# Small constant loads and their waits placed later in the projection and feed-forward stages, and a different attention unit whose mask is added on the tensor engine

A Trainium2 kernel in raw Bass, reviewed for correctness before it was run.

## The reference

~~~python
import numpy as np
import jax
import jax.numpy as jnp
def _softmax(x, axis=-1):
    return jax.nn.softmax(x, axis=axis)
def _gelu(x):
    return jax.nn.gelu(x, approximate=True)
def _silu(x):
    return jax.nn.silu(x)
def _sigmoid(x):
    return jax.nn.sigmoid(x)
def _layernorm(x, axis=-1, eps=1e-05):
    m = jnp.mean(x, axis=axis, keepdims=True)
    v = jnp.var(x, axis=axis, keepdims=True)
    return (x - m) / jnp.sqrt(v + eps)
def _scatter_add(tgt, idx, src, axis=0):
    return tgt.at[idx].add(src)
def _segment_sum(src, seg, n):
    return jax.ops.segment_sum(src, seg, n)
kernel_name = 'mk_cond_seq_d2_seqx_r2_c2df9b'
def setup_inputs(seed: int=0):
    np.random.seed(seed)
    _w = jnp.asarray
    def _rec_inputs():
        import jax
        import jax.numpy as jnp
        _rk = jax.random.key(seed)
        x = -0.000125 + 0.9999 * jax.random.normal(jax.random.fold_in(_rk, 1), (4, 1024, 512), jnp.float32)
        _lenS = 1024 - jax.random.randint(jax.random.fold_in(_rk, 7), (4,), 0, max(1, 1024 // 4) + 1, jnp.int32)
        _lenS2 = 1024 - jax.random.randint(jax.random.fold_in(_rk, 8), (4,), 0, max(1, 1024 // 4) + 1, jnp.int32)
        condB_safetyscore = -0.927215 + 0.920279 * jax.random.normal(jax.random.fold_in(_rk, 11), (4,), jnp.float32)
        itok_B_34_63 = jax.random.randint(jax.random.fold_in(_rk, 13), (4,), 34, 64, jnp.int32)
        fside_Bx16xSxS_0 = -1.47943e-05 + 1.00017 * jax.random.normal(jax.random.fold_in(_rk, 14), (4, 16, 1024, 1024), jnp.float32)
        _validS = jnp.arange(1024)[None, :] < _lenS[:, None]
        _validS2 = jnp.arange(1024)[None, :] < _lenS2[:, None]
        _causal = jnp.tril(jnp.ones((1024, 1024), dtype=bool))
        mask_Bx1xSxS_bk0 = jnp.logical_not(jnp.broadcast_to(_validS[:, None, None, :], (4, 1, 1024, 1024)))
        return (x, condB_safetyscore, itok_B_34_63, fside_Bx16xSxS_0, mask_Bx1xSxS_bk0)
    x, condB_safetyscore, itok_B_34_63, fside_Bx16xSxS_0, mask_Bx1xSxS_bk0 = _rec_inputs()
    def _L0_cond_setup():
        import jax, jax.numpy as jnp
        import numpy as np
        TEMPERATURE = 1.0
        ACT_THRESHOLD = 0.1
        MAX_ACT = 1.0
        SAFETY_KNOB = 1.0
        EPS = 1e-08
        def gram_schmidt(X):
            r = X.shape[1]
            Q = X
            for i in range(r):
                q = Q[:, i]
                q = q / (jnp.linalg.norm(q) + EPS)
                Q = Q.at[:, i].set(q)
                coeffs = q @ Q[:, i + 1:]
                Q = Q.at[:, i + 1:].add(-jnp.outer(q, coeffs))
            return Q
        key = jax.random.key(seed)
        ks = jax.random.split(key, 8)
        B, S, D, R = (8, 2048, 512, 32)
        init_std = 0.02
        return {'hidden_states': jax.random.normal(ks[0], (B, S, D), jnp.float32), 'safety_score': jax.random.normal(ks[1], (B,), jnp.float32), 'U': jax.random.normal(ks[2], (D, R), jnp.float32) * init_std, 'V': jax.random.normal(ks[3], (D, R), jnp.float32) * init_std, 'safety_bias': jnp.zeros((D,), jnp.float32), 'gate_w1': jax.random.normal(ks[4], (D // 4, D), jnp.float32) * (1.0 / np.sqrt(D)), 'gate_b1': jnp.zeros((D // 4,), jnp.float32), 'gate_w2': jax.random.normal(ks[5], (1, D // 4), jnp.float32) * (1.0 / np.sqrt(D // 4)), 'gate_b2': jnp.zeros((1,), jnp.float32), 'resp_w': jax.random.normal(ks[6], (D, R), jnp.float32) * (1.0 / np.sqrt(R)), 'resp_b': jnp.zeros((D,), jnp.float32)}
    _L0_cond_all = _L0_cond_setup()
    _L0_cond_in = {k: v for k, v in _L0_cond_all.items() if k in ('U', 'V', 'safety_bias', 'gate_w1', 'gate_b1', 'gate_w2', 'gate_b2', 'resp_w', 'resp_b')}
    del _L0_cond_all
    def _L1_cond_setup():
        import jax, jax.numpy as jnp
        import numpy as np
        import math
        D_MODEL = 512
        N_HEAD = 16
        HEAD_DIM = D_MODEL // N_HEAD
        D_FF = 2048
        NUM_STEPS = 100.0
        RESCALE = 4000.0
        EPS = 1e-05
        def _sin_emb(t):
            half = D_MODEL // 2
            x = t.astype(jnp.float32) / NUM_STEPS * RESCALE
            freqs = jnp.exp(jnp.arange(half, dtype=jnp.float32) * (-math.log(10000.0) / (half - 1)))
            e = x[:, None] * freqs[None, :]
            return jnp.concatenate([jnp.sin(e), jnp.cos(e)], axis=-1)
        def _ln(x):
            m = jnp.mean(x, axis=-1, keepdims=True)
            v = jnp.var(x, axis=-1, keepdims=True)
            return (x - m) / jnp.sqrt(v + EPS)
        def _gelu2(x):
            return x * jax.nn.sigmoid(1.702 * x)
        key = jax.random.key(seed)
        ks = jax.random.split(key, 24)
        B, S, D, F = (4, 256, D_MODEL, D_FF)
        std = 0.02
        inp = {'src': jax.random.normal(ks[0], (B, S, D), dtype=jnp.float32), 'src_mask': jax.random.randint(ks[1], (B, 1, S, S), 0, 2).astype(bool), 'timestep': jax.random.randint(ks[2], (B,), 0, 100, dtype=jnp.int32), 'attention_bias': jax.random.normal(ks[3], (B, N_HEAD, S, S), dtype=jnp.float32), 'W_ada': jax.random.normal(ks[4], (D, 2 * D), dtype=jnp.float32) * std, 'b_ada': jnp.zeros((2 * D,), dtype=jnp.float32), 'Wq': jax.random.normal(ks[5], (D, D), dtype=jnp.float32) * std, 'bq': jnp.zeros((D,), dtype=jnp.float32), 'Wk': jax.random.normal(ks[6], (D, D), dtype=jnp.float32) * std, 'bk': jnp.zeros((D,), dtype=jnp.float32), 'Wv': jax.random.normal(ks[7], (D, D), dtype=jnp.float32) * std, 'bv': jnp.zeros((D,), dtype=jnp.float32), 'Wo': jax.random.normal(ks[8], (D, D), dtype=jnp.float32) * std, 'bo': jnp.zeros((D,), dtype=jnp.float32), 'W1': jax.random.normal(ks[9], (D, F), dtype=jnp.float32) * std, 'b1': jnp.zeros((F,), dtype=jnp.float32), 'W2': jax.random.normal(ks[10], (F, D), dtype=jnp.float32) * std, 'b2': jnp.zeros((D,), dtype=jnp.float32), 'g2': jnp.ones((D,), dtype=jnp.float32), 'beta2': jnp.zeros((D,), dtype=jnp.float32)}
        return inp
    _L1_cond_all = _L1_cond_setup()
    _L1_cond_in = {k: v for k, v in _L1_cond_all.items() if k in ('W_ada', 'b_ada', 'Wq', 'bq', 'Wk', 'bk', 'Wv', 'bv', 'Wo', 'bo', 'W1', 'b1', 'W2', 'b2', 'g2', 'beta2')}
    del _L1_cond_all
    return {'x': x, 'condB_safetyscore': condB_safetyscore, 'itok_B_34_63': itok_B_34_63, 'fside_Bx16xSxS_0': fside_Bx16xSxS_0, 'mask_Bx1xSxS_bk0': mask_Bx1xSxS_bk0, 'L0_cond_U': _L0_cond_in['U'], 'L0_cond_V': _L0_cond_in['V'], 'L0_cond_safety_bias': _L0_cond_in['safety_bias'], 'L0_cond_gate_w1': _L0_cond_in['gate_w1'], 'L0_cond_gate_b1': _L0_cond_in['gate_b1'], 'L0_cond_gate_w2': _L0_cond_in['gate_w2'], 'L0_cond_gate_b2': _L0_cond_in['gate_b2'], 'L0_cond_resp_w': _L0_cond_in['resp_w'], 'L0_cond_resp_b': _L0_cond_in['resp_b'], 'L1_cond_W_ada': _L1_cond_in['W_ada'], 'L1_cond_b_ada': _L1_cond_in['b_ada'], 'L1_cond_Wq': _L1_cond_in['Wq'], 'L1_cond_bq': _L1_cond_in['bq'], 'L1_cond_Wk': _L1_cond_in['Wk'], 'L1_cond_bk': _L1_cond_in['bk'], 'L1_cond_Wv': _L1_cond_in['Wv'], 'L1_cond_bv': _L1_cond_in['bv'], 'L1_cond_Wo': _L1_cond_in['Wo'], 'L1_cond_bo': _L1_cond_in['bo'], 'L1_cond_W1': _L1_cond_in['W1'], 'L1_cond_b1': _L1_cond_in['b1'], 'L1_cond_W2': _L1_cond_in['W2'], 'L1_cond_b2': _L1_cond_in['b2'], 'L1_cond_g2': _L1_cond_in['g2'], 'L1_cond_beta2': _L1_cond_in['beta2']}
def reference(x, condB_safetyscore, itok_B_34_63, fside_Bx16xSxS_0, mask_Bx1xSxS_bk0, L0_cond_U, L0_cond_V, L0_cond_safety_bias, L0_cond_gate_w1, L0_cond_gate_b1, L0_cond_gate_w2, L0_cond_gate_b2, L0_cond_resp_w, L0_cond_resp_b, L1_cond_W_ada, L1_cond_b_ada, L1_cond_Wq, L1_cond_bq, L1_cond_Wk, L1_cond_bk, L1_cond_Wv, L1_cond_bv, L1_cond_Wo, L1_cond_bo, L1_cond_W1, L1_cond_b1, L1_cond_W2, L1_cond_b2, L1_cond_g2, L1_cond_beta2):
    import jax
    import jax.numpy as jnp
    def _L0_cond_ref(hidden_states, safety_score, U, V, safety_bias, gate_w1, gate_b1, gate_w2, gate_b2, resp_w, resp_b):
        import jax, jax.numpy as jnp
        import numpy as np
        TEMPERATURE = 1.0
        ACT_THRESHOLD = 0.1
        MAX_ACT = 1.0
        SAFETY_KNOB = 1.0
        EPS = 1e-08
        def gram_schmidt(X):
            r = X.shape[1]
            Q = X
            for i in range(r):
                q = Q[:, i]
                q = q / (jnp.linalg.norm(q) + EPS)
                Q = Q.at[:, i].set(q)
                coeffs = q @ Q[:, i + 1:]
                Q = Q.at[:, i + 1:].add(-jnp.outer(q, coeffs))
            return Q
        R = resp_w.shape[1]
        U_o = gram_schmidt(U)
        V_o = gram_schmidt(V)
        basis = U_o @ V_o.T
        pooled = hidden_states.mean(axis=1)
        h1 = jax.nn.relu(pooled @ gate_w1.T + gate_b1)
        base_act = jax.nn.sigmoid(h1 @ gate_w2.T + gate_b2)
        mod = jax.nn.sigmoid(safety_score[:, None] / TEMPERATURE)
        knob = jnp.clip(jnp.asarray(SAFETY_KNOB, hidden_states.dtype), ACT_THRESHOLD, MAX_ACT)
        strength = (base_act * mod * knob)[:, None, :]
        proj = hidden_states @ basis
        feats = proj @ basis.T[:, :R]
        response = feats @ resp_w.T + resp_b + safety_bias
        return hidden_states + strength * response
    def _L1_cond_ref(src, src_mask, timestep, attention_bias, W_ada, b_ada, Wq, bq, Wk, bk, Wv, bv, Wo, bo, W1, b1, W2, b2, g2, beta2):
        import jax, jax.numpy as jnp
        import numpy as np
        import math
        D_MODEL = 512
        N_HEAD = 16
        HEAD_DIM = D_MODEL // N_HEAD
        D_FF = 2048
        NUM_STEPS = 100.0
        RESCALE = 4000.0
        EPS = 1e-05
        def _sin_emb(t):
            half = D_MODEL // 2
            x = t.astype(jnp.float32) / NUM_STEPS * RESCALE
            freqs = jnp.exp(jnp.arange(half, dtype=jnp.float32) * (-math.log(10000.0) / (half - 1)))
            e = x[:, None] * freqs[None, :]
            return jnp.concatenate([jnp.sin(e), jnp.cos(e)], axis=-1)
        def _ln(x):
            m = jnp.mean(x, axis=-1, keepdims=True)
            v = jnp.var(x, axis=-1, keepdims=True)
            return (x - m) / jnp.sqrt(v + EPS)
        def _gelu2(x):
            return x * jax.nn.sigmoid(1.702 * x)
        B, S, D = src.shape
        emb = jax.nn.silu(_sin_emb(timestep)) @ W_ada + b_ada
        scale, shift = jnp.split(emb[:, None, :], 2, axis=-1)
        x = _ln(src) * (1.0 + scale) + shift
        q = (x @ Wq + bq).reshape(B, S, N_HEAD, HEAD_DIM).transpose(0, 2, 1, 3)
        k = (x @ Wk + bk).reshape(B, S, N_HEAD, HEAD_DIM).transpose(0, 2, 1, 3)
        v = (x @ Wv + bv).reshape(B, S, N_HEAD, HEAD_DIM).transpose(0, 2, 1, 3)
        scores = jnp.einsum('bhqd,bhkd->bhqk', q / math.sqrt(HEAD_DIM), k)
        scores = scores + attention_bias
        scores = jnp.where(src_mask, -jnp.inf, scores.astype(jnp.float32))
        probs = jax.nn.softmax(scores, axis=-1).astype(v.dtype)
        ctx = jnp.einsum('bhqk,bhkd->bhqd', probs, v)
        ctx = ctx.transpose(0, 2, 1, 3).reshape(B, S, D)
        x = x + (ctx @ Wo + bo)
        h = _ln(x) * g2 + beta2
        ff = _gelu2(h @ W1 + b1) @ W2 + b2
        return x + ff
    x = _L0_cond_ref(x, condB_safetyscore, L0_cond_U, L0_cond_V, L0_cond_safety_bias, L0_cond_gate_w1, L0_cond_gate_b1, L0_cond_gate_w2, L0_cond_gate_b2, L0_cond_resp_w, L0_cond_resp_b)
    x = _L1_cond_ref(x, mask_Bx1xSxS_bk0, itok_B_34_63, fside_Bx16xSxS_0, L1_cond_W_ada, L1_cond_b_ada, L1_cond_Wq, L1_cond_bq, L1_cond_Wk, L1_cond_bk, L1_cond_Wv, L1_cond_bv, L1_cond_Wo, L1_cond_bo, L1_cond_W1, L1_cond_b1, L1_cond_W2, L1_cond_b2, L1_cond_g2, L1_cond_beta2)
    return x
_drawn_inputs = setup_inputs
def setup_inputs(seed=0):
    import zlib
    import numpy as np
    out = dict(_drawn_inputs(seed))
    spreads = {'L0_cond_safety_bias': (0.0, 0.462),
     'L0_cond_gate_b1': (0.0, 0.8),
     'L0_cond_resp_b': (0.0, 0.424),
     'L1_cond_b_ada': (0.0, 0.1),
     'L1_cond_bq': (0.0, 0.8),
     'L1_cond_bk': (0.0, 0.8),
     'L1_cond_bv': (0.0, 0.1),
     'L1_cond_bo': (0.0, 0.1),
     'L1_cond_b1': (0.0, 0.1),
     'L1_cond_b2': (0.0, 0.1),
     'L1_cond_g2': (1.0, 0.2),
     'L1_cond_beta2': (0.0, 0.335)}
    factors = {'condB_safetyscore': 2.926,
     'fside_Bx16xSxS_0': 6.36,
     'L0_cond_V': 8.0,
     'L0_cond_gate_w1': 8.0,
     'L0_cond_gate_w2': 8.0,
     'L1_cond_Wq': 8.0,
     'L1_cond_Wk': 8.0}
    for name, (base, spread) in spreads.items():
        noise = np.random.default_rng([zlib.crc32(name.encode()), seed]).standard_normal(out[name].shape)
        drawn = base * np.exp(spread * noise) if base else spread * noise
        out[name] = jnp.asarray(drawn.astype(out[name].dtype))
    for name, factor in factors.items():
        out[name] = (out[name] * factor).astype(out[name].dtype)
    return out
~~~

## The kernel before

This version passed the check below.

Parts that the change does not touch are left out, as marked.

~~~python
import math
from contextlib import ExitStack
import numpy as np
import concourse.bass as bass
from concourse import mybir
F32 = mybir.dt.float32
F32R = mybir.dt.float32r
BF16 = mybir.dt.bfloat16
I32 = mybir.dt.int32
U8 = mybir.dt.uint8
ALU = mybir.AluOpType
ACT = mybir.ActivationFunctionType
P = 128
B, S, D, H = 4, 1024, 512, 16
HD = D // H
R = 32
FF = 2048
KC = D // P
FC = FF // P
TB = 512
NT = TB // P
NBLK = B * S // TB
HG = 4
NG = B * H // HG
NQT = S // P
NKC = S // P
QP = 2 * P
NQP = S // QP
UQ = HG * QP // P
UG = NQP * UQ
NBIAS = 16
NPROB = 4
SCORES_AHEAD = 3
BIASED_AHEAD = 3
EXP_AHEAD = 2
PE_MASKS = (7,)
ACT_BOTH = (3,)
MASKED = -1.0e30
HUGE = 3.0e38
LN_EPS = 1e-5
CW = 3 * D + 4
RING = 4
ROUND = 12582912.0
TWO_PI = (6.28125, 0.0019340515136718750, float(2 * math.pi - 6.28125 - 0.0019340515136718750))
PI_MAX = 3.1415925
def at_least(eng, sem, value):
    if isinstance(value, int) and value <= 0:
        return
    eng.wait_ge(sem, value)
def carried(eng, sem):
    eng.wait_ge(sem, 1)
def counted(eng, value):
    return value if isinstance(value, int) else eng.to_reg(value)
# ... lines 54 to 61 left out
class Scope:
    def __init__(self, nc, ctx, prefix):
        self.nc, self.ctx, self.prefix, self.taken = nc, ctx, prefix, []
    def sb(self, name, shape, dt=F32):
        return self.ctx.enter_context(self.nc.sbuf_tensor(self.prefix + name, shape, dt))
    def ps(self, name, shape):
        return self.ctx.enter_context(self.nc.psum_tensor(self.prefix + name, shape, F32))
    def sem(self, name):
        self.taken.append(self.nc.alloc_semaphore(self.prefix + name))
# ... lines 71 to 76 left out
def conditioning(nc, io, keep, scratch):
    with ExitStack() as ctx:
# ... lines 79 to 145 left out
        def _(sp):
            for half, w in enumerate((io["L0_cond_U"], io["L0_cond_V"])):
                sp.dma_start(uv[:, :, half * R:(half + 1) * R], w.rearrange("(c p) r -> p c r", p=P)).then_inc(uv_in, 16)
            sp.dma_start(tok[:, :], io["itok_B_34_63"].partition_broadcast(P)).then_inc(tok_in, 16)
            sp.dma_start(freq[:, :], io["freq"]).then_inc(freq_in, 16)
            sp.dma_start(wada[:, :, :], io["L1_cond_W_ada"].rearrange("(c p) n -> p c n", p=P)).then_inc(ada_in, 16)
            sp.dma_start(bada[:, :], io["L1_cond_b_ada"].partition_broadcast(P)).then_inc(bada_in, 16)
            sp.dma_start(rw[:, :, :], io["L0_cond_resp_w"].rearrange("(c p) r -> p c r", p=P)).then_inc(rw_in, 16)
            sp.dma_start(w1[:, :], io["L0_cond_gate_w1"]).then_inc(w1_in, 16)
            sp.dma_start(gw2[:, :], io["L0_cond_gate_w2"].rearrange("o p -> p o")).then_inc(gate_in, 16)
            sp.dma_start(gb1[:, :], io["L0_cond_gate_b1"].rearrange("(p o) -> p o", o=1)).then_inc(gate_in, 16)
            sp.dma_start(gb2[:, :], io["L0_cond_gate_b2"].partition_broadcast(P)).then_inc(gate_in, 16)
            sp.dma_start(safety[:, :], io["condB_safetyscore"].partition_broadcast(P)).then_inc(gate_in, 16)
            sp.dma_start(rbias[:, 0, :], io["L0_cond_resp_b"].partition_broadcast(P)).then_inc(rb_in, 16)
            sp.dma_start(rbias[:, 1, :], io["L0_cond_safety_bias"].partition_broadcast(P)).then_inc(rb_in, 16)
            for b in range(B):
                if b >= 2:
# ... lines 163 to 286 left out
        def _(act):
# ... lines 288 to 292 left out
            for i in range(R):
# ... lines 294 to 297 left out
                act.wait_ge(dot_set, i + 1)
                act.activation(coef[:, 0:1], dot[:, 0:1], ACT.Copy, scale=later[:, i:i + 1]).then_inc(later_dot, 1)
                if 1 <= i <= 2 * B:
                    b, half = divmod(i - 1, 2)
                    act.wait_ge(ada_ps, i)
                    act.activation(cond[:, b, half * D:(half + 1) * D], p_ada[(i - 1) % 2][:, :], ACT.Copy).then_inc(ada_out, 1)
                if i == 10:
                    act.wait_ge(w1t_ps, 1)
                    act.activation(w1t[:, :, :], p_w1[:, :].rearrange("p (c n) -> p c n", c=KC), ACT.Copy).then_inc(w1t_set, 1)
                if i == 11:
                    act.wait_ge(rw_ps, 1)
                    act.activation(keep["rw"][:, :], p_rw[:, :], ACT.Copy).then_inc(rw_hi, 1)
                if i in (14, 18, 22, 26):
                    b = (i - 14) // 4
                    act.wait_ge(sum_ps, b + 1)
                    act.activation(sums[0:1, b, :], p_sum[b % 2][0:1, :], ACT.Copy).then_inc(sum_set, 1)
                if i == 28:
                    act.wait_ge(pooled_ps, 1)
                    act.activation(pooled[:, :], p_small[:, 0:KC * B], ACT.Copy).then_inc(pooled_set, 1)
                if i == 30:
                    act.wait_ge(hid_ps, 1)
                    act.wait_ge(gate_in, 64)
                    act.activation(hid[:, :], p_small[:, 32:32 + B], ACT.Relu, bias=gb1[:, :], scale=1.0 / S).then_inc(hid_set, 1)
            act.wait_ge(gate_ps, 1)
            act.activation(gate[:, 0, :], p_small[:, 64:64 + B], ACT.Sigmoid, bias=gb2[:, :]).then_inc(gate_set, 1)
# ... lines 323 to 373 left out
def projections(nc, io, keep, scratch):
    with ExitStack() as ctx:
# ... lines 376 to 390 left out
        cond = k.sb("cond", [P, CW])
        bias_v = k.sb("bias_v", [P, D])
        bias_o = k.sb("bias_o", [P, D])
        bias_qk = k.sb("bias_qk", [P, 2, KC])
        mask8 = k.sb("mask8", [P, 2, S], U8)
        maskb = k.sb("maskb", [P, 2, S], BF16)
# ... lines 397 to 400 left out
        xm_bank = p_t + p_resp
        x_in, cond_in, bias_in = k.sem("x_in"), k.sem("cond_in"), k.sem("bias_in")
        mask_in, mask_out = k.sems("mask_in", 2), k.sems("mask_out", 2)
        qk_out, v_out, xo_out = k.sems("qk_out", RING), k.sems("v_out", 2), k.sem("xo_out")
        xt_ps, xt_set, feat_ps, feat_hi, feat_set, resp_ps = (k.sem(n) for n in ("xt_ps", "xt_set", "feat_ps", "feat_hi", "feat_set", "resp_ps"))
        xs_set, y_set, bn_set, stats_set, eps_set, rstd_set = (k.sem(n) for n in ("xs_set", "y_set", "bn_set", "stats_set", "eps_set", "rstd_set"))
        ln_set, scaled_set, xm_set, xo_set, xmt_ps, hi_set, lo_set = (
            k.sem(n) for n in ("ln_set", "scaled_set", "xm_set", "xo_set", "xmt_ps", "hi_set", "lo_set"))
        out_ps, qk_act, qk_lo, v_set, bq_set, mask_set = (k.sem(n) for n in ("out_ps", "qk_act", "qk_lo", "v_set", "bq_set", "mask_set"))
        ctx.callback(k.close)
        block = ctx.enter_context(nc.Block())
        NQK = 2 * KC
        NOUT = NQK + NT
        NMASK = B * NQT // NBLK
        scale = 1.0 / math.sqrt(HD)
        x_blk = io["x"].rearrange("b (n t p) d -> (b n) p t d", t=NT, p=P)
        xo_blk = scratch["xo"].rearrange("(n t p) d -> n p t d", t=NT, p=P)
        mask_blk = io["mask_Bx1xSxS_bk0"].rearrange("b o (t p) k -> (b o t) p k", p=P)
        parts = [scratch[n].rearrange("(m g) s r n -> m g s r n", g=KC) for n in ("q", "k")]
        v_blk = scratch["v"].rearrange("(m g) p t c -> m t p g c", g=KC)
        def slots(eng, prologue, slot):
            prologue(0)
            slot(0, False)
            with eng.Fori(1, NBLK - 1) as m:
                slot(m, False)
            slot(NBLK - 1, True)
        @block.sync
        def _(sp):
            sp.dma_start(bias_v[:, :], io["L1_cond_bv"].partition_broadcast(P)).then_inc(bias_in, 16)
            sp.dma_start(bias_o[:, :], io["L1_cond_bo"].partition_broadcast(P)).then_inc(bias_in, 16)
            sp.dma_start(bias_qk[:, 0, :], io["L1_cond_bq"].rearrange("(c p) -> p c", p=P)).then_inc(bias_in, 16)
            sp.dma_start(bias_qk[:, 1, :], io["L1_cond_bk"].rearrange("(c p) -> p c", p=P)).then_inc(bias_in, 16)
            def load(n):
                at_least(sp, y_set, NT * n)
                sp.dma_start(x[:, :, :], x_blk[n]).then_inc(x_in, 16)
            def load_cond(n, b):
                at_least(sp, xm_set, NT * n)
                sp.dma_start(cond[:, :], scratch["cond"][b].partition_broadcast(P)).then_inc(cond_in, 16)
            def store_xo(n):
                sp.wait_ge(xo_set, NT * (n + 1))
                sp.dma_start(xo_blk[n], xo[:, :, :]).then_inc(xo_out, 16)
            def slot(m, last):
                for i in range(NQK):
                    side, g = divmod(i, KC)
                    sp.wait_ge(qk_act, NQK * m + i + 1)
                    sp.dma_start(parts[side][m, g, 0], out_hi[:, i % RING, :].bitcast(F32)).then_inc(qk_out[i % RING], 16)
                    sp.wait_ge(qk_lo, NQK * m + i + 1)
                    sp.dma_start(parts[side][m, g, 1], out_lo[:, i % RING, :].bitcast(F32)).then_inc(qk_out[i % RING], 16)
                more = not last and not (isinstance(m, int) and m == NBLK - 2)
                if more:
                    load(m + 2)
                for t in range(NT):
                    sp.wait_ge(v_set, NT * m + t + 1)
                    sp.dma_start(v_blk[m, t], v[:, t % 2, :].rearrange("p (g c) -> p g c", g=KC)).then_inc(v_out[t % 2], 16)
                if more:
                    load_cond(m + 2, (m + 2) // 2)
                if not last:
                    store_xo(m + 1)
            load(0)
            load_cond(0, 0)
            load(1)
            load_cond(1, 0)
            store_xo(0)
            slot(0, False)
            with sp.Fori(1, NBLK - 2) as m:
                slot(m, False)
            slot(NBLK - 2, False)
            slot(NBLK - 1, True)
            for i in range(RING):
                sp.wait_ge(qk_out[i], 32 * NBLK * NQK // RING)
            for i in range(2):
                sp.wait_ge(v_out[i], 16 * NBLK * NT // 2)
            sp.wait_ge(xo_out, 16 * NBLK)
        @block.gpsimd
        def _(pool):
            pool.wait_ge(bias_in, 64)
            def residual(n):
                at_least(pool, xo_out, 16 * n)
                for t in range(NT):
                    pool.wait_ge(xm_set, NT * n + t + 1)
                    pool.tensor_tensor(xo[:, t, :], y[:, t, :], bias_o[:, :], ALU.add).then_inc(xo_set, 1)
            def front(n):
                pool.wait_ge(cond_in, 16 * (n + 1))
                pool.wait_ge(x_in, 16 * (n + 1))
                pool.wait_ge(xt_ps, KC * (n + 1))
                for t in range(NT):
                    pool.tensor_tensor(x[:, t, :], x[:, t, :], cond[:, 2 * D:3 * D], ALU.add).then_inc(xs_set, 1)
                for t in range(NT):
                    pool.wait_ge(stats_set, NT * n + t + 1)
                    pool.tensor_tensor(rstd[:, t, 0:1], meanvar[:, t, 1:2], keep["eps"][:, :], ALU.add).then_inc(eps_set, 1)
                    pool.wait_ge(eps_set, NT * n + t + 1)
                    pool.tensor_tensor(rstd[:, t, 1:2], rstd[:, t, 0:1], keep["neghalf"][:, :], ALU.pow).then_inc(rstd_set, 1)
                residual(n)
            front(0)
            front(1)
# ... lines 496 to 569 left out
                for i in range(NOUT):
                    output(m, i)
                    if last:
                        continue
                    if i == 0:
                        for c in range(KC):
                            transpose_x(m + 1, c)
                    if i == 1:
                        features(m + 1)
                    if 2 <= i < 2 + NT:
                        response(m + 1, i - 2)
                    if i == NOUT - 2:
                        for c in range(KC):
                            transpose_xm(m + 1, c)
            slots(pe, front, slot)
        @block.scalar
        def _(act):
            act.wait_ge(bias_in, 64)
            act.activation(bias_qk[:, 0, :], bias_qk[:, 0, :], ACT.Copy, scale=scale).then_inc(bq_set, 1)
            act.wait_ge(bq_set, 1)
            def mask_tile(m, i):
                buf = i % 2
                act.wait_ge(mask_in[buf], 16 * (NMASK // 2 * m + i // 2 + 1))
                at_least(act, mask_out[buf], 16 * (NMASK // 2 * m + i // 2))
                act.activation(maskb[:, buf, :], mask8[:, buf, :], ACT.Copy, scale=MASKED).then_inc(mask_set, 1)
                act.wait_ge(mask_set, NMASK * m + i + 1)
                act.dma_start(scratch["mask"][NMASK * m + i], maskb[:, buf, :]).then_inc(mask_out[buf], 16)
                if not (isinstance(m, int) and m == NBLK - 1 and i >= NMASK - 2):
                    act.dma_start(mask8[:, buf, :], mask_blk[NMASK * m + i + 2]).then_inc(mask_in[buf], 16)
            for i in range(2):
                act.dma_start(mask8[:, i, :], mask_blk[i]).then_inc(mask_in[i], 16)
            def empty_xt(n, c):
                act.wait_ge(xt_ps, KC * n + c + 1)
                at_least(act, feat_ps, n)
                act.activation(xt[:, c, :], p_t[c % 2][:, :], ACT.Copy).then_inc(xt_set, 1)
            def high(n, c):
                act.wait_ge(xmt_ps, KC * n + c + 1)
                at_least(act, out_ps, NOUT * n)
                act.activation(xm_hi[:, c, :], xm_bank[c][:, :], ACT.Copy).then_inc(hi_set, 1)
            def front(n):
                for c in range(KC):
                    empty_xt(n, c)
                for c in range(KC):
                    high(n, c)
            def slot(m, last):
                for i in range(NOUT):
                    if i < NQK:
                        side, j = divmod(i, KC)
                        r = i % RING
                        act.wait_ge(out_ps, NOUT * m + i + 1)
                        at_least(act, qk_out[r], 32 * (NQK // RING * m + i // RING))
                        bias = bias_qk[:, side, j:j + 1]
                        act.activation(out_f[:, r, :], p_out[i % 3][:, :], ACT.Identity, bias=bias, scale=(scale, 1.0)[side])
                        act.activation(out_hi[:, r, :], p_out[i % 3][:, :], ACT.Identity, bias=bias, scale=(scale, 1.0)[side]).then_inc(qk_act, 1)
                    if i == 0 and not last:
                        for c in range(KC):
                            empty_xt(m + 1, c)
                    if 4 <= i < 4 + NMASK:
                        mask_tile(m, i - 4)
                if not last:
                    for c in range(KC):
                        high(m + 1, c)
            slots(act, front, slot)
            for buf in range(2):
                act.wait_ge(mask_out[buf], 16 * NBLK * NMASK // 2)
        @block.vector
        def _(dve):
            dve.wait_ge(bias_in, 64)
            def cut_features(n):
                dve.wait_ge(feat_ps, n + 1)
                at_least(dve, resp_ps, NT * n)
                dve.tensor_copy(feat[:, :], p_feat[:, :]).then_inc(feat_hi, 1)
                dve.wait_ge(feat_hi, n + 1)
                low = slice(2 * R, 4 * R)
                dve.tensor_tensor(feat[low, :], p_feat[low, :], feat[low, :].bitcast(F32), ALU.subtract).then_inc(feat_set, 1)
            def condition(n, t):
                tile = NT * n + t + 1
                dve.wait_ge(resp_ps, tile)
                dve.wait_ge(xs_set, tile)
                if t == 0:
                    at_least(dve, xmt_ps, KC * n)
                    at_least(dve, xo_set, NT * n)
                dve.scalar_tensor_tensor(y[:, t, :], p_resp[t % 2][:, :], cond[:, 3 * D:3 * D + 1], x[:, t, :],
                                         ALU.mult, ALU.add).then_inc(y_set, 1)
                dve.wait_ge(y_set, tile)
# ... lines 655 to 661 left out
                dve.wait_ge(stats_set, tile)
                dve.tensor_scalar(y[:, t, :], y[:, t, :], meanvar[:, t, 0:1], rstd[:, t, 1:2], ALU.subtract, ALU.mult).then_inc(ln_set, 1)
                dve.wait_ge(ln_set, tile)
                dve.tensor_tensor(y[:, t, :], y[:, t, :], cond[:, 0:D], ALU.mult).then_inc(scaled_set, 1)
                dve.wait_ge(scaled_set, tile)
                dve.tensor_tensor(y[:, t, :], y[:, t, :], cond[:, D:2 * D], ALU.add).then_inc(xm_set, 1)
            def low(n, c):
                dve.wait_ge(hi_set, KC * n + c + 1)
                dve.tensor_tensor(xm_lo[:, c, :], xm_bank[c][:, :], xm_hi[:, c, :].bitcast(F32), ALU.subtract).then_inc(lo_set, 1)
            def front(n):
                cut_features(n)
                for t in range(NT):
                    condition(n, t)
                for t in range(NT):
                    modulate(n, t)
                for c in range(KC):
                    low(n, c)
            def slot(m, last):
                for i in range(NOUT):
                    if i < NQK:
                        dve.wait_ge(qk_act, NQK * m + i + 1)
                        r = i % RING
                        dve.tensor_tensor(out_lo[:, r, :], out_f[:, r, :], out_hi[:, r, :].bitcast(F32), ALU.subtract).then_inc(qk_lo, 1)
                    else:
                        t = i - NQK
                        dve.wait_ge(out_ps, NOUT * m + i + 1)
                        at_least(dve, v_out[t % 2], 16 * (NT // 2 * m + t // 2))
                        dve.tensor_tensor(v[:, t % 2, :], p_out[i % 3][:, :], bias_v[:, :], ALU.add).then_inc(v_set, 1)
                    if last:
                        continue
                    if i == 1:
                        cut_features(m + 1)
                    if 2 <= i < 2 + NT:
                        condition(m + 1, i - 2)
                    if 4 <= i < 4 + NT:
# ... lines 697 to 701 left out
def attention(nc, io, keep, scratch):
    with ExitStack() as ctx:
# ... lines 704 to 720 left out
        p_ctx, p_rec = p_pair[:, 0:QP], p_pair[:, QP:2 * QP]
        bias_in, q_in, key_in, mask_in = k.sems("bias_in", NBIAS), k.sems("q_in", 2), k.sems("key_in", HG), k.sems("mask_in", NQT)
        half_ps, tb_act = k.sem("half_ps"), k.sem("tb_act")
        val_in, ctx_out, key_set = k.sems("val_in", 2), k.sems("ctx_out", 2), k.sem("key_set")
# ... lines 725 to 730 left out
        VALUES_AT = ((0,), (1,), (2,), (3, 4), (5,), (6,), (7,), ())
# ... lines 732 to 734 left out
        QUARTERS = [slice(s * HD, (s + 1) * HD) for s in range(4)]
        Q_PARTS, KEY_PARTS = (0, 0, 1, 1), (0, 1, 0, 1)
        FREE_AT = 5
        KEY_AT = UG - 6
# ... lines 739 to 743 left out
        def masked_before(j):
            return sum(i % UQ not in PE_MASKS for i in range(j))
        def second_halves(g, j, by_scalar):
            def counts(i):
# ... lines 748 to 760 left out
        def _(sp):
# ... lines 762 to 774 left out
            def group(b, i, masks):
                g = HG * b + i
                very_first = isinstance(g, int) and g == 0
                for j in range(UG):
# ... lines 779 to 786 left out
                    at_least(sp, prob_set, UG * g + j - NBIAS + 1)
                    sp.dma_start(bias[:, j % NBIAS, :], bias_u[HG * g + h, 2 * u + t]).then_inc(bias_in[j % NBIAS], 16)
                    if very_first and j == 0:
                        load_mask(b, i, u)
# ... lines 791 to 798 left out
        def _(pool):
            def group(g, first, last):
                for j in range(UG):
                    u, h, t = unit(j)
                    if j % UQ in PE_MASKS:
                        continue
                    if j % UQ == 0:
                        pool.wait_ge(mask_in[2 * u], 16 * (g // HG + 1))
                        pool.wait_ge(mask_in[2 * u + 1], 16 * (g // HG + 1))
                    buf = j % NBIAS
                    pool.wait_ge(bias_in[buf], 16 * (UG // NBIAS * g + j // NBIAS + 1))
                    pool.tensor_tensor(bias[:, buf, :], bias[:, buf, :], mask[:, 2 * u + t, :], ALU.add).then_inc(masked, 1)
            with pool.Fori(0, NG) as g:
                group(g, False, False)
        @block.tensor
        def _(pe):
            def scores(g, j):
# ... lines 816 to 819 left out
                if j < UQ and t == 0:
                    pe.wait_ge(key_set, HG * g + h + 1)
                on_pe = j % UQ in PE_MASKS
                if on_pe:
                    pe.wait_ge(mask_in[2 * u + t], 16 * (g // HG + 1))
# ... lines 825 to 895 left out
        def _(act):
            def exponentials(g, j):
# ... lines 898 to 903 left out
                col = t * HG + h
                act.activation(prob[:, j % NPROB, :], bias[:, j % NBIAS, :], ACT.Exp, bias=negmax[:, u % 2, col:col + 1], scale=-1.0,
                               accum_out=total[:, u % 2, col:col + 1]).then_inc(prob_set, 1)
            def half_a(g, j):
# ... lines 908 to 911 left out
                act.activation(probt[:, u % 2, h, 0:NKC // 2, t * P:(t + 1) * P], p_ta[:, :].rearrange("p (c n) -> p c n", n=P),
                               ACT.Copy).then_inc(ta_set, 1)
                if j % UQ in ACT_BOTH:
                    act.wait_ge(tb_ps, UG * g + j + 1)
                    act.activation(probt[:, u % 2, h, NKC // 2:NKC, t * P:(t + 1) * P], p_tb[j % 2][:, :].rearrange("p (c n) -> p c n", n=P),
                                   ACT.Copy).then_inc(tb_act, 1)
            def reciprocals(g, u):
                pairs = NQP * g + u
                act.wait_ge(rec_ps, pairs + 1)
                at_least(act, ctx_set, pairs)
                act.activation(recipt[:, :], p_rec, ACT.Copy).then_inc(rec_set, 1)
            def store(g, u):
                act.wait_ge(ctx_set, NQP * g + u + 1)
# ... lines 925 to 957 left out
        def _(dve):
            def biased(g, j):
                u, h, t = unit(j)
                s = UG * g + j
                if j % UQ not in PE_MASKS:
                    addend, there = masked, counted(dve, masked_before(UG) * g + masked_before(j) + 1)
                else:
                    addend, there = bias_in[j % NBIAS], counted(dve, 16 * (UG // NBIAS * g + j // NBIAS + 1))
                scored = counted(dve, s + 1)
                before = counted(dve, s - 2 * UQ + UQ)
# ... lines 968 to 1031 left out
def feed_forward(nc, io, keep, scratch, out):
    with ExitStack() as ctx:
# ... lines 1034 to 1051 left out
        o = k.sb("o", [P, NT, D])
        g2 = k.sb("g2", [P, KC])
        beta2 = k.sb("beta2", [P, KC])
        b1 = k.sb("b1", [P, 2, FC])
        b2 = k.sb("b2", [P, D])
        p_h = [k.ps(f"p_h{i}", [P, 512]) for i in range(2)]
        p_o = [k.ps(f"p_o{i}", [P, 512]) for i in range(NT)]
        p_f = [k.ps(f"p_f{i}", [P, 512]) for i in range(2)]
        t_bank = p_f + p_h
        w_in, small_in, cx_in, y_in, yb_out, yb_in, o_out = (
            k.sems("w_in", NT), k.sem("small_in"), k.sem("cx_in"), k.sem("y_in"), k.sem("yb_out"), k.sems("yb_in", NT), k.sems("o_out", NT))
        w_hi, w_lo, b1_set, cx_hi_set, cx_set, proj_ps, y_set, bn_set, stats_set, eps_set, rstd_set = (
            k.sem(n) for n in ("w_hi", "w_lo", "b1_set", "cx_hi_set", "cx_set", "proj_ps", "y_set", "bn_set", "stats_set", "eps_set", "rstd_set"))
        yb_set, ln_set, t_ps, htf_set, hi_set, lo_set, up_ps, sig_set, act_set, act_hi_set, act_lo_set, down_ps, out_ps, o_set = (
            k.sem(n) for n in ("yb_set", "ln_set", "t_ps", "htf_set", "hi_set", "lo_set", "up_ps", "sig_set", "act_set", "act_hi_set",
# ... lines 1067 to 1074 left out
        FIRST = len(pieces)
# ... lines 1076 to 1079 left out
            if g < FF // D:
                pieces.append((w1_v[g, f % KC], w1, (f % KC, slice(g * D, (g + 1) * D))))
            due.append(len(pieces))
        def due_w1(f):
            return FIRST if f < KC else due[KC * (f // KC) - 1]
        xo_blk = scratch["xo"].rearrange("(n t p) d -> n p t d", t=NT, p=P)
        yb_blk = scratch["yb"].rearrange("(n t p) d -> n t p d", t=NT, p=P)
        out_blk = out.rearrange("b (n t p) d -> (b n) t p d", t=NT, p=P)
        ctx_blk = scratch["ctx"].rearrange("(n c) p (t q) -> n t p c q", c=KC, t=NT)
        def slots(eng, front, slot):
            front(0)
            slot(0, False)
            with eng.Fori(1, NBLK - 1) as m:
                slot(m, False)
            slot(NBLK - 1, True)
        @block.sync
        def _(sp):
            sp.dma_start(b1[:, 0, :], io["L1_cond_b1"].rearrange("(f p) -> p f", p=P)).then_inc(small_in, 16)
            sp.dma_start(g2[:, :], io["L1_cond_g2"].rearrange("(c p) -> p c", p=P)).then_inc(small_in, 16)
            sp.dma_start(beta2[:, :], io["L1_cond_beta2"].rearrange("(c p) -> p c", p=P)).then_inc(small_in, 16)
            sp.dma_start(b2[:, :], io["L1_cond_b2"].partition_broadcast(P)).then_inc(small_in, 16)
            def load_y(n):
                at_least(sp, t_ps, KC * n)
                sp.dma_start(y[:, :, :], xo_blk[n]).then_inc(y_in, 16)
            def load_cx(n, t):
                at_least(sp, cx_set, NT * n + t)
                sp.dma_start(cx[:, :, :], ctx_blk[n, t]).then_inc(cx_in, 16)
            def store_yb(n, t):
                sp.wait_ge(yb_set, NT * n + t + 1)
                sp.dma_start(yb_blk[n, t], yb[:, :]).then_inc(yb_out, 16)
            def load_yb(m, t):
                written, free = counted(sp, 16 * (NT * m + t + 1)), counted(sp, 16 * m)
                sp.wait_ge(yb_out, written)
                at_least(sp, o_out[t], free)
                sp.dma_start(o[:, t, :], yb_blk[m, t]).then_inc(yb_in[t], 16)
            def store_o(m, t):
                sp.wait_ge(o_set, NT * m + t + 1)
                sp.dma_start(out_blk[m, t], o[:, t, :]).then_inc(o_out[t], 16)
# ... lines 1118 to 1120 left out
                    load_cx(n, t)
                    if t >= 2:
                        store_yb(n, t - 2)
                for t in range(NT - 2, NT):
                    store_yb(n, t)
            def outputs(m):
                for t in range(NT):
                    load_yb(m, t)
                for t in range(NT):
                    store_o(m, t)
            def load_pieces(first, end):
                for n in range(first, end):
                    at_least(sp, w_lo, n - NT + 1)
                    sp.dma_start(o[:, n % NT, :], pieces[n][0]).then_inc(w_in[n % NT], 16)
            load_pieces(0, KC)
            load_cx(0, 0)
            load_y(0)
            for t in range(1, NT):
                load_cx(0, t)
                load_pieces(KC + t - 1, KC + t)
                if t >= 2:
                    store_yb(0, t - 2)
            for t in range(NT - 2, NT):
                store_yb(0, t)
            load_pieces(FIRST - 1, FIRST)
            for f in range(FC):
                load_pieces(due[f - 1] if f else FIRST, due[f])
                if f == 0:
                    load_y(1)
                if f in (0, 2, 4, 6):
                    load_cx(1, f // 2)
                if f in (4, 6, 8, 10):
                    store_yb(1, f // 2 - 2)
            sp.wait_ge(w_lo, len(pieces))
            outputs(0)
# ... lines 1156 to 1162 left out
        def _(pool):
            pool.wait_ge(small_in, 64)
            def front(n):
                for t in range(NT):
                    tile = NT * n + t + 1
                    pool.wait_ge(y_set, tile)
                    at_least(pool, yb_out, 16 * (tile - 1))
                    pool.tensor_tensor(yb[:, :], y[:, t, :], b2[:, :], ALU.add).then_inc(yb_set, 1)
                    pool.wait_ge(stats_set, tile)
                    pool.tensor_tensor(rstd[:, t, 0:1], meanvar[:, t, 1:2], keep["eps"][:, :], ALU.add).then_inc(eps_set, 1)
# ... lines 1173 to 1243 left out
                for f in range(FC):
                    if f + 2 < FC:
                        up(m, f + 2)
                    down(m, f)
                    if last:
                        continue
                    if f in (1, 3, 5, 7):
                        project(m + 1, (f - 1) // 2)
                    if f == FC - 4:
                        transpose(m + 1, 0)
                        transpose(m + 1, 1)
                    if f == FC - 2:
                        transpose(m + 1, 2)
                        transpose(m + 1, 3)
            slots(pe, front, slot)
        @block.scalar
        def _(act):
            act.wait_ge(small_in, 64)
            act.activation(b1[:, 1, :], b1[:, 0, :], ACT.Copy, scale=1.702).then_inc(b1_set, 1)
            act.wait_ge(b1_set, 1)
            def cut(first, end):
                for n in range(first, end):
                    _, w, at = pieces[n]
                    act.wait_ge(w_in[n % NT], 16 * (n // NT + 1))
                    act.activation(w[0][:, at[0], at[1]], o[:, n % NT, :], ACT.Copy).then_inc(w_hi, 1)
            def high_cx(n, t):
                tile = NT * n + t
                act.wait_ge(cx_in, 16 * (tile + 1))
                at_least(act, proj_ps, tile - 1)
                act.activation(cx_hi[:, t % 2, :, :], cx[:, :, :], ACT.Copy).then_inc(cx_hi_set, 1)
            def normed(n, c):
                act.wait_ge(t_ps, KC * n + c + 1)
                at_least(act, up_ps, FC * n)
                at_least(act, lo_set, KC * n + c - 1)
                act.activation(ht_f[:, c % 2, :], t_bank[c][:, :], ACT.Identity, scale=g2[:, c:c + 1], bias=beta2[:, c:c + 1]).then_inc(htf_set, 1)
                act.activation(ht_hi[:, c, :], t_bank[c][:, :], ACT.Identity, scale=g2[:, c:c + 1], bias=beta2[:, c:c + 1]).then_inc(hi_set, 1)
            def front(n):
                cut(0, KC)
                for t in range(NT):
                    high_cx(n, t)
                cut(KC, FIRST)
                for c in range(KC):
                    normed(n, c)
            def slot(m, last):
                for f in range(FC):
                    if isinstance(m, int) and m == 0:
                        cut(due[f - 1] if f else FIRST, due[f])
                    i = FC * m + f
                    act.wait_ge(up_ps, i + 1)
                    at_least(act, act_lo_set, i - 1)
                    at_least(act, act_hi_set, i - 1)
                    act.activation(act_f[:, f % 2, :], p_h[f % 2][:, :], ACT.Sigmoid, scale=1.702, bias=b1[:, 1, f:f + 1]).then_inc(sig_set, 1)
                    if last:
                        continue
                    if f in (0, 2, 4, 6):
                        high_cx(m + 1, f // 2)
                    if f == FC - 1:
                        for c in range(KC):
                            normed(m + 1, c)
            slots(act, front, slot)
        @block.vector
        def _(dve):
            dve.wait_ge(small_in, 64)
            def cut(first, end):
                for n in range(first, end):
                    dve.wait_ge(w_hi, n + 1)
                    _, w, at = pieces[n]
                    dve.tensor_tensor(w[1][:, at[0], at[1]], o[:, n % NT, :], w[0][:, at[0], at[1]].bitcast(F32), ALU.subtract).then_inc(w_lo, 1)
            def low_cx(n, t):
                dve.wait_ge(cx_hi_set, NT * n + t + 1)
                dve.tensor_tensor(cx_lo[:, t % 2, :, :], cx[:, :, :], cx_hi[:, t % 2, :, :].bitcast(F32), ALU.subtract).then_inc(cx_set, 1)
            def attended(n, t):
                tile = NT * n + t + 1
                dve.wait_ge(proj_ps, tile)
                dve.wait_ge(y_in, 16 * (n + 1))
                dve.tensor_tensor(y[:, t, :], p_f[t % 2][:, :], y[:, t, :], ALU.add).then_inc(y_set, 1)
                dve.wait_ge(y_set, tile)
                dve.bn_stats(stats[:, t, :], y[:, t, :]).then_inc(bn_set, 1)
                carried(dve, bn_set)
                dve.wait_ge(bn_set, tile)
# ... lines 1324 to 1327 left out
                dve.wait_ge(stats_set, tile)
                dve.wait_ge(yb_set, tile)
                dve.tensor_scalar(y[:, t, :], y[:, t, :], meanvar[:, t, 0:1], rstd[:, t, 1:2], ALU.subtract, ALU.mult).then_inc(ln_set, 1)
            def low(n, c):
                dve.wait_ge(hi_set, KC * n + c + 1)
                dve.wait_ge(htf_set, KC * n + c + 1)
                dve.tensor_tensor(ht_lo[:, c, :], ht_f[:, c % 2, :], ht_hi[:, c, :].bitcast(F32), ALU.subtract).then_inc(lo_set, 1)
            def front(n):
                cut(0, KC)
                for t in range(NT):
                    low_cx(n, t)
                    if t:
                        attended(n, t - 1)
                attended(n, NT - 1)
                for t in range(NT):
                    normalize(n, t)
                cut(KC, FIRST)
                for c in range(KC):
                    low(n, c)
            def slot(m, last):
                for f in range(FC):
                    if isinstance(m, int) and m == 0:
                        cut(due[f - 1] if f else FIRST, due[f])
                    i = FC * m + f
                    b = f % 2
                    dve.wait_ge(sig_set, i + 1)
                    dve.scalar_tensor_tensor(act_f[:, b, :], p_h[b][:, :], b1[:, 0, f:f + 1], act_f[:, b, :], ALU.add, ALU.mult).then_inc(act_set, 1)
                    dve.wait_ge(act_set, i + 1)
                    if f < 2:
                        at_least(dve, out_ps, NT * m)
                        at_least(dve, down_ps, (FC - 1) * m)
                    else:
                        dve.wait_ge(down_ps, (FC - 1) * m + f - 1)
                    dve.tensor_copy(act_hi[:, b, :], act_f[:, b, :]).then_inc(act_hi_set, 1)
                    dve.wait_ge(act_hi_set, i + 1)
# ... lines 1363 to 1382 left out
def build_stages(nc, io, out):
    scratch = {
        "cond": nc.dram_tensor("cond_scratch", (B, CW), F32).ap(),
        "q": nc.dram_tensor("q_scratch", (NBLK * KC, 2, P, TB), F32).ap(),
        "k": nc.dram_tensor("k_scratch", (NBLK * KC, 2, P, TB), F32).ap(),
        "v": nc.dram_tensor("v_scratch", (NBLK * KC, P, NT, P), F32).ap(),
        "mask": nc.dram_tensor("mask_scratch", (B * NQT, P, S), BF16).ap(),
        "xo": nc.dram_tensor("xo_scratch", (B * S, D), F32).ap(),
        "ctx": nc.dram_tensor("ctx_scratch", (NBLK * KC, P, TB), F32).ap(),
        "yb": nc.dram_tensor("yb_scratch", (B * S, D), F32).ap(),
# ... lines 1393 to 1409 left out
def kernel(**inputs):
# ... lines 1411 to 1414 left out
    for name, value in [*inputs.items(), ("freq", frequencies())]:
        a = np.ascontiguousarray(value)
        arrays[f"in_{name}"] = a
        io[name] = nc.dram_tensor(f"in_{name}", a.shape, mybir.dt.from_np(a.dtype), kind="ExternalInput").ap()
    out = nc.dram_tensor("out", (B, S, D), F32, kind="ExternalOutput").ap()
# ... lines 1420 to 1423 left out
~~~

## The change

The projection and feed-forward stages should begin their first large loads and their first real work sooner. The bias, gain and offset vectors are therefore queued behind the first activation and weight loads, and most engines wait for them only just before first use. The scaling of the q bias and of `b1` moves to the end of the part of the scalar engine's prologue that does not need them. In attention, the unit of each eight whose mask goes through a matmul instead of a pool add moves from 7 to 3, the unit whose two probability halves the scalar engine already empties.

~~~diff
--- before.py
+++ after.py
@@ -32,9 +32,9 @@
 NPROB = 4
 SCORES_AHEAD = 3
 BIASED_AHEAD = 3
 EXP_AHEAD = 2
-PE_MASKS = (7,)
+PE_MASKS = (3,)
 ACT_BOTH = (3,)
 MASKED = -1.0e30
 HUGE = 3.0e38
 LN_EPS = 1e-5
@@ -425,12 +425,8 @@
                 slot(m, False)
             slot(NBLK - 1, True)
         @block.sync
         def _(sp):
-            sp.dma_start(bias_v[:, :], io["L1_cond_bv"].partition_broadcast(P)).then_inc(bias_in, 16)
-            sp.dma_start(bias_o[:, :], io["L1_cond_bo"].partition_broadcast(P)).then_inc(bias_in, 16)
-            sp.dma_start(bias_qk[:, 0, :], io["L1_cond_bq"].rearrange("(c p) -> p c", p=P)).then_inc(bias_in, 16)
-            sp.dma_start(bias_qk[:, 1, :], io["L1_cond_bk"].rearrange("(c p) -> p c", p=P)).then_inc(bias_in, 16)
             def load(n):
                 at_least(sp, y_set, NT * n)
                 sp.dma_start(x[:, :, :], x_blk[n]).then_inc(x_in, 16)
             def load_cond(n, b):
@@ -457,8 +453,12 @@
                 if not last:
                     store_xo(m + 1)
             load(0)
             load_cond(0, 0)
+            sp.dma_start(bias_v[:, :], io["L1_cond_bv"].partition_broadcast(P)).then_inc(bias_in, 16)
+            sp.dma_start(bias_o[:, :], io["L1_cond_bo"].partition_broadcast(P)).then_inc(bias_in, 16)
+            sp.dma_start(bias_qk[:, 0, :], io["L1_cond_bq"].rearrange("(c p) -> p c", p=P)).then_inc(bias_in, 16)
+            sp.dma_start(bias_qk[:, 1, :], io["L1_cond_bk"].rearrange("(c p) -> p c", p=P)).then_inc(bias_in, 16)
             load(1)
             load_cond(1, 0)
             store_xo(0)
             slot(0, False)
@@ -472,10 +472,10 @@
                 sp.wait_ge(v_out[i], 16 * NBLK * NT // 2)
             sp.wait_ge(xo_out, 16 * NBLK)
         @block.gpsimd
         def _(pool):
-            pool.wait_ge(bias_in, 64)
             def residual(n):
+                pool.wait_ge(bias_in, 64)
                 at_least(pool, xo_out, 16 * n)
                 for t in range(NT):
                     pool.wait_ge(xm_set, NT * n + t + 1)
                     pool.tensor_tensor(xo[:, t, :], y[:, t, :], bias_o[:, :], ALU.add).then_inc(xo_set, 1)
@@ -583,11 +583,8 @@
                             transpose_xm(m + 1, c)
             slots(pe, front, slot)
         @block.scalar
         def _(act):
-            act.wait_ge(bias_in, 64)
-            act.activation(bias_qk[:, 0, :], bias_qk[:, 0, :], ACT.Copy, scale=scale).then_inc(bq_set, 1)
-            act.wait_ge(bq_set, 1)
             def mask_tile(m, i):
                 buf = i % 2
                 act.wait_ge(mask_in[buf], 16 * (NMASK // 2 * m + i // 2 + 1))
                 at_least(act, mask_out[buf], 16 * (NMASK // 2 * m + i // 2))
@@ -610,8 +607,11 @@
                 for c in range(KC):
                     empty_xt(n, c)
                 for c in range(KC):
                     high(n, c)
+                act.wait_ge(bias_in, 64)
+                act.activation(bias_qk[:, 0, :], bias_qk[:, 0, :], ACT.Copy, scale=scale).then_inc(bq_set, 1)
+                act.wait_ge(bq_set, 1)
             def slot(m, last):
                 for i in range(NOUT):
                     if i < NQK:
                         side, j = divmod(i, KC)
@@ -633,9 +633,8 @@
             for buf in range(2):
                 act.wait_ge(mask_out[buf], 16 * NBLK * NMASK // 2)
         @block.vector
         def _(dve):
-            dve.wait_ge(bias_in, 64)
             def cut_features(n):
                 dve.wait_ge(feat_ps, n + 1)
                 at_least(dve, resp_ps, NT * n)
                 dve.tensor_copy(feat[:, :], p_feat[:, :]).then_inc(feat_hi, 1)
@@ -675,8 +674,9 @@
                 for t in range(NT):
                     modulate(n, t)
                 for c in range(KC):
                     low(n, c)
+                dve.wait_ge(bias_in, 64)
             def slot(m, last):
                 for i in range(NOUT):
                     if i < NQK:
                         dve.wait_ge(qk_act, NQK * m + i + 1)
@@ -1093,12 +1093,8 @@
                 slot(m, False)
             slot(NBLK - 1, True)
         @block.sync
         def _(sp):
-            sp.dma_start(b1[:, 0, :], io["L1_cond_b1"].rearrange("(f p) -> p f", p=P)).then_inc(small_in, 16)
-            sp.dma_start(g2[:, :], io["L1_cond_g2"].rearrange("(c p) -> p c", p=P)).then_inc(small_in, 16)
-            sp.dma_start(beta2[:, :], io["L1_cond_beta2"].rearrange("(c p) -> p c", p=P)).then_inc(small_in, 16)
-            sp.dma_start(b2[:, :], io["L1_cond_b2"].partition_broadcast(P)).then_inc(small_in, 16)
             def load_y(n):
                 at_least(sp, t_ps, KC * n)
                 sp.dma_start(y[:, :, :], xo_blk[n]).then_inc(y_in, 16)
             def load_cx(n, t):
@@ -1134,8 +1130,12 @@
                     sp.dma_start(o[:, n % NT, :], pieces[n][0]).then_inc(w_in[n % NT], 16)
             load_pieces(0, KC)
             load_cx(0, 0)
             load_y(0)
+            sp.dma_start(b1[:, 0, :], io["L1_cond_b1"].rearrange("(f p) -> p f", p=P)).then_inc(small_in, 16)
+            sp.dma_start(g2[:, :], io["L1_cond_g2"].rearrange("(c p) -> p c", p=P)).then_inc(small_in, 16)
+            sp.dma_start(beta2[:, :], io["L1_cond_beta2"].rearrange("(c p) -> p c", p=P)).then_inc(small_in, 16)
+            sp.dma_start(b2[:, :], io["L1_cond_b2"].partition_broadcast(P)).then_inc(small_in, 16)
             for t in range(1, NT):
                 load_cx(0, t)
                 load_pieces(KC + t - 1, KC + t)
                 if t >= 2:
@@ -1257,11 +1257,8 @@
                         transpose(m + 1, 3)
             slots(pe, front, slot)
         @block.scalar
         def _(act):
-            act.wait_ge(small_in, 64)
-            act.activation(b1[:, 1, :], b1[:, 0, :], ACT.Copy, scale=1.702).then_inc(b1_set, 1)
-            act.wait_ge(b1_set, 1)
             def cut(first, end):
                 for n in range(first, end):
                     _, w, at = pieces[n]
                     act.wait_ge(w_in[n % NT], 16 * (n // NT + 1))
@@ -1281,8 +1278,11 @@
                 cut(0, KC)
                 for t in range(NT):
                     high_cx(n, t)
                 cut(KC, FIRST)
+                act.wait_ge(small_in, 64)
+                act.activation(b1[:, 1, :], b1[:, 0, :], ACT.Copy, scale=1.702).then_inc(b1_set, 1)
+                act.wait_ge(b1_set, 1)
                 for c in range(KC):
                     normed(n, c)
             def slot(m, last):
                 for f in range(FC):
@@ -1302,9 +1302,8 @@
                             normed(m + 1, c)
             slots(act, front, slot)
         @block.vector
         def _(dve):
-            dve.wait_ge(small_in, 64)
             def cut(first, end):
                 for n in range(first, end):
                     dve.wait_ge(w_hi, n + 1)
                     _, w, at = pieces[n]
@@ -1341,8 +1340,9 @@
                 attended(n, NT - 1)
                 for t in range(NT):
                     normalize(n, t)
                 cut(KC, FIRST)
+                dve.wait_ge(small_in, 64)
                 for c in range(KC):
                     low(n, c)
             def slot(m, last):
                 for f in range(FC):
~~~

## The check

The check is the build for the chip, then a run in the instruction-level simulator with its race detector on. The run must end, and the outputs must be finite and agree with the reference within bounds. The ways it can end:

A. it passes
B. a data race: two accesses to the same memory (SBUF, PSUM or DRAM) that nothing orders, a PSUM bank conflict among them
C. a semaphore race: a wait that different increments can meet, or an increment or clear that is not ordered with a wait and can change what the wait sees
D. deadlock or hang: instructions wait on each other for ever, whether the build finds the cycle, the simulator stops, or the run times out
E. NaN or inf turns up in an output or on the way
F. wrong values: finite, but they differ from the reference by more than the check allows
G. a read of memory that was never written or still holds another tile's data, or an access out of bounds
H. the build refuses the kernel: no space, an operand or instruction that the hardware rules do not allow, or a check of the builder such as low-precision accumulation
I. the chip stops the program with an error

## The review, before the run

**Projection constants, `bias_in`.** Four loads each add 16 and every wait asks for 64, so only all four together can satisfy it. The Trainium skill (DMA: Bandwidth & Descriptors) says only the full count of 16 per DMA means the data has landed. Waiting for the sum of all four needs no order among them.

Readers and the waits that cover them:
- `bias_o` is read only in `residual`, which now opens with `pool.wait_ge(bias_in, 64)`. Repeating that wait on every trip is harmless, since the semaphore stays at 64.
- `bias_qk` is read by the scalar engine in `slot`. The wait, the in-place scale and `act.wait_ge(bq_set, 1)` end `front`. `slots` calls `prologue(0)` once, so the scale is applied once, not per block.
- `bias_v` is read by the vector engine in `slot`, after the new wait at the end of its `front`. The visible parts of `cut_features`, `condition`, `modulate` and `low` use no bias.

**Deadlock in projections.** The sync queue runs `load(0)` and `load_cond(0, 0)`, whose `at_least` value is 0, then the four constants. It first blocks in `load(1)` on `y_set` 4. That count needs `xs_set`, which pool produces before `residual(0)`. `store_xo(0)` needs `residual(0)`, whose constants are already queued. No cycle.

**Stage boundary.** The scalar engine's first act in projections is now the `mask8` load, with no wait before it. The old sync queue also wrote SBUF and raised semaphores immediately, so the block boundary and `k.close` must already separate the stages. The body of `close` is not shown.

**Feed-forward constants, `small_in`.** `load_pieces(0, KC)` asks for `w_lo` at n-3, at most 0. `load_cx(0, 0)` and `load_y(0)` also ask for 0, so the four constants are queued without blocking. They precede `store_yb(0, 0)`, which needs pool's `b2` add; pool keeps its wait at the top.
- The scalar engine waits before `normed`, the first reader of `g2` and `beta2`, and before the sigmoid, the reader of `b1[:, 1]`.
- The vector engine waits before `low`, and `b1[:, 0]` is first read in `slot`.
- This `front` also runs only once, as `front(0)`.

**Attention counts.** UQ = 8, UG = 32 and NBIAS = 16. Pool skips units 3, 11, 19 and 27, so `masked` rises 28 per group, as before. `masked_before(4)` is 3, so unit 4 waits for `28g + 4`: pool units 0, 1, 2 and 4. Unit 7 waits for `28g + 7`. Units 3 and 19 use bias slot 3; 11 and 27 use slot 11. The vector engine waits for those slots at `16 * (2g + j//16 + 1)`, matching two loads per slot per group.

**Bias slot reuse.** The sync queue waits for `prob_set` at `UG * g + j - NBIAS + 1`. The previous user's exponential has therefore finished, whichever engine added the mask.

**Mask reuse.** Pool's last read of the odd mask is now unit 7, while the tensor engine's is unit 3. A reload at unit 8u of the next batch follows a `prob_set` wait covering steps through `UG*g + 8u - 17`. The last old use is step `UG*g + 8u - 25`. The exponential follows `biased`, which should follow both the scores and `masked`, so both readers are covered. Most of `load_mask` and its call sites are not shown, so this rests on loads at or near unit 8u.

**Tensor-engine wait.** `pe.wait_ge(mask_in[2 * u + t], ...)` now comes at unit 3. Pool needs the same mask at unit 0, so it should already be queued. With three scores ahead, units 0 to 2 cross a group boundary; unit 3 does not.

**Numerics.** Units 3 and 7 both have t = 1 and take the same path. Adding -1e30 through the matmul already ran in every query pair. `ACT_BOTH` at unit 3 concerns only the transposed probabilities and their own semaphores.

The place deserving least trust is the hidden mask reload, if any wait there was written for unit 7.

A 0.88, B 0.04, C 0.02, D 0.03, E 0.005, F 0.01, G 0.005, H 0.01, I 0.00

Forecast: A.

## The result

The version passed the check.

## Which parts matter

Each of these was run through the same check:

- the change without its part at lines 461 to 478 (from `load(1)`) of the kernel before: deadlocked ("DeadlockException: Deadlock detected! / simulate(): machine quiescent with 14 timeline(s) still parked — deadlock: /   core 0 I-1071: parked on SemWait { wait: SyncWait { sync_type: semaphore, id: 121, ant_name: Some("a_y_set"), wait_mode: sem_ge_imm, wait_value: Some(4), wait_reg: None }, receive_overhead_ns: 0 }")
- the change without its part at lines 679 to 1100 (from `def slot(m, last):`) of the kernel before: failed with a data race ("RaceCondition: Single-core race (core 0) / WRITE(f_b1) without proper synchronization with prior op WRITE(f_b1) that updates f_small_in to 16, but this WRITE only waited on f_small_in >= 0 since its last clear or decrement (784 increments before that are not counted). Both are SDMA packets (numbered per (queue, engine) ring, over the whole run, in the order their producers registered them): prior is packets on HWDGE queue of SP (qSPDynamicHW) engines 0,1,2,3,4,5,6,7,8,9,10,11,12,13,14,15 (#1141 on engine 0); current is packets on HWDGE queue of SP (qSPDy")
- the change without its part at lines 1138 to 1263 (from `for t in range(1, NT):`) of the kernel before: deadlocked ("DeadlockException: Deadlock detected! / simulate(): machine quiescent with 12 timeline(s) still parked — deadlock: /   core 0 I-10173: parked on SemWait { wait: SyncWait { sync_type: semaphore, id: 104, ant_name: Some("f_small_in"), wait_mode: sem_ge_imm, wait_value: Some(64), wait_reg: None }, receive_overhead_ns: 8 }")

## Why

**Projection loads.** After the change the sync queue runs `load(0)`, `load_cond(0, 0)`, the four constants, then `load(1)`. The first two wait for counts of 0, so all four loads are queued before the queue can block. It first blocks in `load(1)`, on `y_set` 4.

The run without the part from line 461 shows that these loads are needed, not where in the queue they must stand. That part inserts the four loads and moves pool's wait from its top into `residual`. Their old copies are removed by another part, so nothing in that run ever raised `bias_in`. In code order pool stood at `pool.wait_ge(bias_in, 64)`, ahead of `front(0)`, so `xs_set` never rose. The vector engine's `condition` waits for `xs_set` before it raises `y_set`. The message shows a wait parked on `a_y_set` at 4 without naming its engine; it matches `load(1)` on the sync queue.

The place matters too. If the four loads came after `store_xo(0)`, that store would wait for `xo_set` from `residual(0)`, and `residual` would wait for loads queued behind the store. This was not run.

**Projection readers.** `bias_o` is read after the wait in `residual`. `bias_qk` is scaled at the end of the scalar engine's `front`, which `slots` runs once, and `act.wait_ge(bq_set, 1)` orders the scaled values before `slot`. Scaling inside `slot` instead would apply the factor on every block (not run).

`bias_v` is ordered twice. The vector engine waits at the end of its `front`. In `slot` it also passes `dve.wait_ge(qk_act, NQK * m + i + 1)` for the eight q and k outputs before any v output, and the scalar engine raises `qk_act` only after its own `bias_in` wait. The run without the part from line 679 lacks the vector engine's wait, old and new alike. Its reported failure is a race in feed-forward, not one on `bias_v`. That fits the second ordering, but the missing wait was not run alone.

**Feed-forward loads.** The same run kept the old four loads at the top of the sync queue as well as the new ones. It failed with `WRITE(f_b1) without proper synchronization with prior op WRITE(f_b1)`. Both are DMAs on the one SP queue, and the detector did not take their order there as enough. As written, the move therefore needs the old copies removed.

The run without the part from line 1138 has neither copy. It parked on `f_small_in` at 64, a count that nothing could raise. With the change whole, `load_pieces(0, KC)`, `load_cx(0, 0)` and `load_y(0)` wait for 0 or less. The constants follow, and the first wait that can block is in `load_cx(0, 1)`, for `cx_set` 1. Behind `store_yb(0, 0)` the constants would deadlock, since pool needs `small_in` before it raises `yb_set` (not run).

`g2`, `beta2` and `b1[:, 1, :]` are read after the scalar engine's wait ahead of `normed`. The vector engine reads `b1[:, 0, :]` in `slot`, after its wait ahead of `low`.

**`PE_MASKS`.** Both values take four units per group out of pool's work, so `masked` rises 28 per group either way. `masked_before`, pool's `continue` and the tensor engine's `on_pe` all read the one constant. Had one of them named 7 by hand, either the count would not match pool's adds or some units would get the mask twice and others not at all (not run).

The evidence does not isolate the `PE_MASKS` change. It passed as part of the whole, and most of the mask reload code is left out above. No time was measured.

## On a chip

No run above was on a chip, so whether the later constant loads shorten either stage is open. The waits for the full 64 do agree with the Trainium skill (DMA: Bandwidth & Descriptors), which says data has landed only when every DMA's full 16 has arrived.

## The review in hindsight

The forecast was right. A step it rested on was tracing the sync queue to its first blocking wait in each stage: "It first blocks in `load(1)` on `y_set` 4", and for feed-forward that the constants are queued "without blocking" and "precede `store_yb(0, 0)`". The run without the projection insertion parked on that same `y_set` 4, and the run without the feed-forward insertion parked on `small_in`. Both runs lacked the loads altogether, so they confirm who needs the loads but do not test other positions in the queue.

One claim went further than the printed code: "Units 3 and 7 both have t = 1", and with it "Pool's last read of the odd mask is now unit 7". The body of `unit(j)` is left out, so the mapping from unit to `t` was assumed. The argument did not need it, because the tensor engine waits on `mask_in[2 * u + t]` for whichever `t` the unit has, and pool waits for both masks at the first unit; the bound on mask reuse counts to the last unit of the eight, whatever its `t`.

For `bias_v` the review credited only the new wait at the end of `front`. It did not notice that `qk_act` already orders that read behind the scalar engine's wait.

## What to carry to other kernels

When a constant load moves later in an issuing queue, find the first wait in that queue that can block, and check that the load stands before any wait whose producer needs the constant. Check the move from both ends: with both copies left in, the two writes raced although they shared one queue, and with neither copy the consumers waited for ever. Wait for the sum of the full increments of all loads that share the semaphore with no order among them.
